# A change to a kernel

A Trainium2 kernel in raw Bass. Each change is traced through the code before it is run; then its result is given, and at the end why.

## The inputs

The reference program's inputs, by name, type and shape:

~~~text
x: float32 [32, 112, 320]
ctx_2048: float32 [32, 375, 512]
fside_S_0: float32 [112]
L0_xattn_Wq: float32 [320, 320]
L0_xattn_Wk: float32 [320, 512]
L0_xattn_Wv: float32 [320, 512]
L0_xattn_Wk_ip: float32 [320, 512]
L0_xattn_Wv_ip: float32 [320, 512]
L0_xattn_Wo: float32 [320, 320]
L0_xattn_bo: float32 [320]
L1_xattn_W_q: float32 [320, 320]
L1_xattn_W_k: float32 [512, 320]
L1_xattn_W_v: float32 [512, 320]
L1_xattn_W_k_ip: float32 [512, 320]
L1_xattn_W_v_ip: float32 [512, 320]
L1_xattn_W_out: float32 [320, 320]
L1_xattn_b_out: float32 [320]
~~~

## The kernel

This version passes the check below. Parts that the changes do not touch are left out, as marked.

~~~python
from contextlib import ExitStack
import concourse.bass as bass
from concourse import mybir
from concourse.alu_op_type import AluOpType as ALU
B, S, C, T, E = 32, 112, 320, 375, 512
H, D = 20, 16
TEXT0, TEXT1, NIP = 77, 371, 4
# ... lines 8 to 17 stand in the diff
HALVES = [(0, 12), (12, 20)]
MT = [(0, 0), (128, 0), (192, 64)]
NI = B * NIP
GO = [0, T - NIP, T - NIP + 243]
TEXT_TILE = 3
class Order:
    def __init__(self):
        self.stages, self.nth, self.many = [], {}, {}
        self.ring, self.slot, self.freed = {}, {}, {}
    def add(self, kind, *key):
        self.many[kind] = self.many.get(kind, 0) + 1
        self.nth[kind, key] = self.many[kind]
        self.stages.append((kind, key))
    def at(self, kind, *key):
        return self.nth[kind, key]
    def share(self, buffer, slots, what, signal, value):
        ends = self.ring.setdefault(buffer, [])
        self.slot[buffer, what] = len(ends) % slots
        self.freed[buffer, what] = ends[len(ends) - slots] if len(ends) >= slots else None
        ends.append((signal, value))
def stage_order():
    o = Order()
    later = []
    tile, uses = [0], [0]
    def in_bank(what, signal, value):
        o.share("R", 3, what, signal, value)
    def flush():
        now = later[:]
# ... lines 46 to 53 stand in the diff
        o.share("rem", 2, ("k", b, l, m), "k_low", o.at("k", b, l, m))
    def queries(b, l):
        o.add("q", b, l)
        in_bank(("q", b, l), "q_rem", o.at("q", b, l))
# ... lines 58 to 72 stand in the diff
        def next_tokens():
            if done[0] < len(vs):
# ... lines 75 to 77 left out
        yield
        for b, l, t in todo:
            if l is None:
# ... lines 81 to 97 stand in the diff
        todo = ((n, 0, 0), (b, 1, 0), (b, None, 0), (b, 1, 1), (b, None, 1), (b, 1, 2), (b, None, 2), (n, 0, 1), (n, 0, 2))
        tail = values([x for x in todo if x[0] < B])
        if n < B:
# ... lines 101 to 127 left out
    def scores(b, l, g):
        n = uses[0]
# ... lines 130 to 146 stand in the diff
            n = scores(b, 1, g) if g < NG else None
            if g:
                o.add("y", b, g - 1, prev)
                for j in range(3):
                    in_bank(("y", prev, j), "w_times_y", 3 * (o.many["y"] - 1) + j + 1)
            between(g, False)
# ... lines 153 to 167 stand in the diff
        o.add("o_mm", b, 0)
        in_bank(("o_mm", b, 0), "x_added", o.at("o_mm", b, 0))
        yield
        o.add("x1_T", b)
        in_bank(("x1_T", b), "x1_T_copied", o.at("x1_T", b))
        yield
# ... lines 174 to 179 stand in the diff
        in_bank(("ns_T", b), "ns_sum", o.at("ns_T", b))
        yield
# ... lines 182 to 307 left out
class Waiter:
    def __init__(self, engine):
        self.engine, self.passed = engine, {}
    def wait_ge(self, sem, value):
        if self.passed.get(sem.name, 0) < value:
            self.passed[sem.name] = value
            self.engine.wait_ge(sem, value)
class Steps:
    def __init__(self):
        self.n = 0
    def one(self):
# ... lines 319 to 325 stand in the diff
        def sb(name, shape, dt=fp32):
            return ctx.enter_context(nc.sbuf_tensor(name, shape, dt))
        def pb(name, shape, dt=fp32):
            return ctx.enter_context(nc.psum_tensor(name, shape, dt))
        def sem(name):
            return ctx.enter_context(nc.semaphore(name))
# ... lines 332 to 343 left out
        Qs = [sb(f"Qs{i}", [102, H, S], bf16) for i in range(2)]
        kst = [sb(f"kst{i}", [128, 3, T], bf16) for i in range(2)]
# ... lines 346 to 362 stand in the diff
        xT = sb("xT", [128, 3, 128])
        x1 = [sb(f"x1_{i}", [S, C]) for i in range(2)]
# ... lines 365 to 372 stand in the diff
        mrem = sb("mrem", [2 * H, S])
        ms = sb("ms", [2 * H, 3, S], bf16)
        sip = [sb(f"sip{i}", [S, H, NIP]) for i in range(2)]
        num = sb("num", [S, H, NIP])
        zs = sb("zs", [S, H])
# ... lines 378 to 387 left out
        ident = sb("ident_sb", [128, 128])
        sel = sb("sel_sb", [128, NG, 32])
        mip = sb("mip_sb", [128, 1])
# ... lines 391 to 399 left out
        ST = pb("ST", [128, 3, 512])
        PN = pb("PN", [128, 2, 512])
        PV, NS = PN[:, 0, :], PN[:, 1, :]
        R = [pb(f"R{i}", [128, 512]) for i in range(3)]
# ... lines 404 to 418 stand in the diff
            sem(n) for n in ("d_bound", "d_root", "fused", "fus_less", "ip_exp", "ip_weights", "ip_T", "ip_T_copied",
                             "ip_mm", "ip_added", "num_read"))
        o_T, o_T_copied, o_mm, x_added, x1_T, x1_T_copied = (
            sem(n) for n in ("o_T", "o_T_copied", "o_mm", "x_added", "x1_T", "x1_T_copied"))
        kip_mm, kip_hi, kip_rem, kip_mid, kip_low = (sem(n) for n in ("kip_mm", "kip_hi", "kip_rem", "kip_mid", "kip_low"))
        vip_mm, vip_copied, nip_mm, nip_max, nip_root, csq_made, ones_set, vbd_made = (
            sem(n) for n in ("vip_mm", "vip_copied", "nip_mm", "nip_max", "nip_root", "csq_made", "ones_set", "vbd_made"))
# ... lines 426 to 436 stand in the diff
        d_kr = [[sem(f"d_kr{l}{i}") for i in range(2)] for l in range(2)]
        d_qw = [sem(f"d_qw{i}") for i in range(2)]
        d_qr = [sem(f"d_qr{i}") for i in range(2)]
        d_m = [sem(f"d_m{i}") for i in range(2)]
        d_vw, d_v = sem("d_vw"), sem("d_v")
# ... lines 442 to 445 left out
        at, slot = o.at, o.slot
# ... lines 447 to 454 left out
        for (kind, key), n in o.nth.items():
# ... lines 456 to 458 left out
        for (kind, key), n in o.nth.items():
            if kind == "v_mm" and key[2] != TEXT_TILE:
                user_of_parts[key[3]] = n
        def free(w, buffer, what):
            if o.freed[buffer, what]:
                signal, value = o.freed[buffer, what]
                w.wait_ge(freed_by[signal], value)
        def parts_ready(j, b, l, t):
            return (parts_dve, at("parts_dve", b, l, t)) if ("parts_dve", (b, l, t)) in o.nth else (
# ... lines 468 to 485 stand in the diff
        def tensor(e):
            w = Waiter(e)
            for kind, key in o.stages:
# ... lines 489 to 491 left out
                elif kind == "k":
                    b, l, m = key
                    c0 = 256 if l is None else 128 * m
# ... lines 495 to 503 left out
                    else:
                        w.wait_ge(d_load["wk0"], 16)
                        for k in range(4):
                            e.matmul(r[:, 0:128], wk[0][:, k, c0:c0 + 128], c[:, k, 0:128], start=k == 0, stop=k == 3,
                                     skip_group_check=True)
                        w.wait_ge(d_load["wkip0"], 16)
                        for k in range(3):
                            e.matmul(r[:, TEXT0:T], wk[1][:, k, c0:c0 + 128], c[:, k, TEXT0:T], start=k == 0, stop=False,
                                     skip_group_check=True)
                        e.matmul(r[:, TEXT0:T], wk[1][:, 3, c0:c0 + 128], c[:, 3, TEXT0:T], start=False, stop=True,
                                 skip_group_check=True).then_inc(k_mm, 1)
# ... lines 515 to 585 left out
                elif kind == "s_max":
                    b, l, h0, wide = key
                    n, to = (3, ST) if wide else (2, PN)
# ... lines 589 to 606 left out
                elif kind == "scores":
# ... lines 608 to 611 left out
                    for u in range(3):
                        for h in range(GH):
                            if u < 2 or h < GH - 1:
                                e.matmul(ST[:, u, S * h:S * h + S], Ks[l][0:m, GH * g + h, 128 * u:128 * u + 128],
                                         Qs[l][0:m, GH * g + h, :], start=True, stop=True)
                    h = GH * g + GH - 1
                    e.matmul(ST[:, 2, S * GH - S:S * GH], Ks[l][0:m, h, 256:384], Qs[l][0:m, h, :], start=True,
# ... lines 619 to 645 stand in the diff
                    w.wait_ge(p_round, at("p_round", n))
                    for j in range(3):
                        free(w, "R", ("y", n, j))
                        r, nj = R[slot["R", ("y", n, j)]], ROWS[j]
                        for u in range(j + 1):
# ... lines 651 to 653 left out
                            if u < j:
                                e.matmul(r[0:nj, 0:QW], Gl[0:ROWS[u], q:q + nj], pr[0:ROWS[u], QW * u:QW * u + QW],
                                         start=False, stop=False)
                        e.matmul(r[0:nj, 0:QW], Gl[0:nj, GO[j]:GO[j] + nj], pr[0:nj, QW * j:QW * j + QW], start=False,
# ... lines 658 to 681 stand in the diff
                        free(w, "NS", ("ns", b))
                    for j in range(3):
                        w.wait_ge(w_times_y, 3 * (NG * b + g) + j + 1)
                        e.matmul(NS[32 * j:32 * j + 32, 0:QW], sel[0:ROWS[j], g, :],
                                 w2[n % 2][0:ROWS[j], QW * j:QW * j + QW], start=g == 0, stop=g == NG - 1,
                                 skip_group_check=True).then_inc(ns_mm, 1)
                elif kind == "o_T":
                    b, l = key
# ... lines 690 to 696 stand in the diff
                        e.transpose(r[0:128, S * k:S * k + S], o_sum[:, 128 * k:128 * k + 128], ident[0:S, 0:S])
                    e.transpose(r[0:64, 2 * S:3 * S], o_sum[:, 256:320], ident[0:S, 0:S]).then_inc(o_T, 1)
# ... lines 699 to 729 left out
                elif kind == "ip_mm":
                    b, = key
                    free(w, "R", ("ip_mm", b))
                    w.wait_ge(ip_T_copied, b + 1)
                    w.wait_ge(vbd_made, b + 1)
# ... lines 735 to 741 stand in the diff
                return e.scalar_tensor_tensor(out=to, in0=x, scalar=s, in1=y, op0=op0, op1=op1)
            def parts_sum(to, x):
                return e.tensor_reduce(to, x, X, ALU.add)
# ... lines 745 to 750 stand in the diff
                    j, n = nk[key], TEXT1 if l == 1 else T
                    i = slot["rem", ("k",) + key]
# ... lines 753 to 770 left out
                elif kind == "image_values":
# ... lines 772 to 776 left out
                    e.tensor_scalar(nv, R[slot["R", "image_norms"]][:, 0:NI], EPS2, None, ALU.max).then_inc(nip_max, 1)
                    w.wait_ge(nip_root, 1)
                    e.reciprocal(nv, nv).then_inc(dve_step, own.one())
                    w.wait_ge(dve_step, own.n)
                    e.tensor_scalar(nv, nv, 0.5, None, ALU.mult).then_inc(dve_step, own.one())
                    w.wait_ge(dve_step, own.n)
# ... lines 783 to 789 stand in the diff
                    w.wait_ge(wv_hi, at("weights", l))
                    tt(wvl[l][:], raw, wvh[l][:].bitcast(fp32), ALU.subtract).then_inc(wv_low, 1)
# ... lines 792 to 794 left out
                elif kind == "parts":
                    b, l, t, j, who = key
                    if who == "dve":
# ... lines 798 to 801 left out
                        if j >= 2:
                            w.wait_ge(v_mm, user_of_parts[j - 2])
# ... lines 804 to 816 stand in the diff
                    ps = R[slot["R", ("g", b, t)]][0:n, 128 * t:T]
                    w.wait_ge(g_hi, at("g", b, t))
# ... lines 819 to 822 left out
                elif kind == "q":
                    b, l = key
                    ps = R[slot["R", ("q",) + key]][:, 0:384].rearrange("p (m q) -> p m q", m=3)[:, :, 0:S]
# ... lines 826 to 832 left out
                elif kind == "s_max":
                    b, l, h0, wide = key
                    n, to = (3, ST) if wide else (2, PN)
# ... lines 836 to 841 left out
                    else:
# ... lines 843 to 845 left out
                        e.tensor_copy(sip[b % 2][:, h0:h0 + n, :], to[0:S, 0:n, TEXT1:T]).then_inc(s_max_read, 1)
                elif kind == "m_neg":
                    b, l = key
                    n, m_ = (2 * H, m0) if l == 0 else (H, m1)
                    i = at("m_neg", b, l)
# ... lines 851 to 865 stand in the diff
                    w.wait_ge(p_round, k)
                    if k > 2:
                        w.wait_ge(ns_mm, 3 * (k - 2))
                    if k > NG:
                        w.wait_ge(ns_T, (k - 1) // NG)
                    stt(w2[n % 2][:], p32[n % 2][:], 2.0, pr[:].bitcast(fp32), ALU.mult, ALU.subtract).then_inc(w_made, 1)
                elif kind == "y":
                    b, g, n = key
                    k = at("p_round", n)
                    for j in range(3):
                        nj = ROWS[j]
                        w.wait_ge(y_mm, 3 * (k - 1) + j + 1)
# ... lines 878 to 920 stand in the diff
                    w.wait_ge(o_mm, at("o_mm", b, l))
                    if l == 0:
# ... lines 923 to 925 left out
                        tt(x_[:], r[0:S, 0:C], xn[:], ALU.add).then_inc(x_added, 1)
                    else:
                        w.wait_ge(x1_T, b + 1)
                        tt(x_[:], r[0:S, 0:C], x_[:], ALU.add).then_inc(x_added, 1)
# ... lines 930 to 936 stand in the diff
                        "p (h j g) -> p g h j", j=3, g=32)[:, 0:NG]).then_inc(ns_sum, 1)
                    w.wait_ge(ns_sum, b + 1)
                    w.wait_ge(dve_step, own.n)
                    stt(d2[:].rearrange("p (g h) -> p g h", h=GH), zq[:].rearrange("p (g h) -> p g h", h=GH), EPS2 / 2,
                        by_g, ALU.mult, ALU.max).then_inc(d_bound, 1)
# ... lines 942 to 974 left out
        def scalar(e):
            w = Waiter(e)
            def copy(to, x, scale=1.0):
                return e.activation(to, x, ACT.Copy, scale=scale)
            for kind, key in o.stages:
# ... lines 980 to 1020 left out
                elif kind == "parts":
                    b, l, t, j, who = key
                    if who == "pool":
                        n = 119 if t == 2 else 128
                        w.wait_ge(d_ctx[b % 2], 16 * (b // 2 + 1))
                        if j >= 2:
                            w.wait_ge(v_mm, user_of_parts[j - 2])
                        copy(ch[j % 2][:, :, 0:n], cT[b % 2][:, :, 128 * t:128 * t + n]).then_inc(c_hi, 1)
                elif kind == "v":
                    b, l, t = key
# ... lines 1031 to 1052 stand in the diff
                    ps = R[slot["R", ("g", b, t)]][0:n, 128 * t:T]
# ... lines 1054 to 1076 stand in the diff
                    i = at("q", b, l)
                    w.wait_ge(q_mm, i)
                    if i > 1:
                        w.wait_ge(d_qw[q_before[key][1]], 48 * (q_before[key][0] + 1))
                    copy(qst[:, :, 0, :], ps, 0.25).then_inc(q_hi, 1)
                elif kind == "m_T":
# ... lines 1083 to 1089 left out
                    copy(ms[0:n, 0, :], r[0:n, 0:S]).then_inc(m_hi, 1)
                elif kind == "scores":
                    b, l, g, n = key
                    i = n % 2
# ... lines 1094 to 1106 stand in the diff
                    if k > 1:
                        w.wait_ge(y_mm, 3 * (k - 1))
                        w.wait_ge(w_made, k - 1)
                    e.activation(pr[:].rearrange("p (u q) -> p u q", u=3), ST[:, :, 0:QW], ACT.Exp).then_inc(p_round, 1)
# ... lines 1111 to 1150 left out
        def gpsimd(e):
            w, own = Waiter(e), Steps()
            def less(to, x, y):
                return e.tensor_tensor(to, x, y, ALU.subtract)
            for kind, key in o.stages:
                if kind == "start":
# ... lines 1157 to 1168 stand in the diff
                    w.wait_ge(d_load["small"], 48)
# ... lines 1170 to 1184 left out
                elif kind == "parts":
                    b, l, t, j, who = key
                    if who == "pool":
                        n = 119 if t == 2 else 128
# ... lines 1189 to 1215 stand in the diff
                    less(qst[:, :, 2, :], qrem[:], qst[:, :, 1, :]).then_inc(q_low, 1)
                elif kind == "m_split":
# ... lines 1218 to 1220 left out
                    less(mrem[0:n, :], mrem[0:n, :], ms[0:n, 0, :]).then_inc(pool_step, own.one())
                    w.wait_ge(pool_step, own.n)
# ... lines 1223 to 1235 stand in the diff
                    e.tensor_tensor(vbd[:], vbd[:], bmask[:], ALU.mult).then_inc(vbd_made, 1)
        def sync(e):
# ... lines 1238 to 1245 left out
            for kind, key in o.stages:
# ... lines 1247 to 1293 left out
                elif kind == "k":
                    b, l, m = key
                    j, c0 = nk[key], 256 if l is None else 128 * m
# ... lines 1297 to 1303 left out
                elif kind == "k_stack":
                    b, l, part = key
                    h0, h1 = HALVES[part]
# ... lines 1307 to 1350 left out
        pv_nth, s_nth, l_of, ready_nth, q_before, m_before = {}, {}, {}, {}, {}, {}
        firsts, rounds, q_last, m_last = 0, 0, None, None
        for kind, key in o.stages:
# ... lines 1354 to 1397 left out
    mip = np.ones((128, 1), np.float32)
# ... lines 1399 to 1427 left out
~~~

## The check

Each version is built for the chip and then run in the instruction-level simulator with its race detector on. The run must end, and the outputs must be finite and agree with the reference within bounds. A version can fail by a data race, a semaphore race, a deadlock, NaN or inf, wrong values, a read of memory that it has not written, or a refusal by the build. The simulator fills memory that was never written with NaN and refuses most reads of bytes that still belong to an earlier tile.

## Change 1, to the kernel above

~~~diff
--- before.py
+++ after.py
@@ -8,10 +8,10 @@
 KW = 384
 GH, NG = 4, 5
 QW = GH * S
-PADQ = 128 - S
+FV0, FV1 = D + 1, D + 1 + NIP
 ROWS = [128, 128, 115]
+PV_PARTS = [((0, 1), (2, 3), (4,)), ((0, 1, 2, 3), (4,))]
 EPS2 = 1e-24
-LOG_P = 8.317766166719343
 QPART = [0, 1, 2, 0, 1, 0]
 KPART = [0, 0, 0, 1, 1, 2]
 CT = [(0, 128), (128, 128), (256, 64)]
@@ -46,8 +46,6 @@
         later.clear()
         for stage in now:
             o.add(*stage)
-            if stage[0] == "g4_split":
-                later.append(("w4",) + stage[1:])
     def keys(b, l, m):
         o.add("k", b, l, m)
         in_bank(("k", b, l, m), "k_rem", o.at("k", b, l, m))
@@ -58,15 +56,11 @@
     def tokens(j, b, l, t, who):
         o.add("parts", b, l, t, j, who)
         o.add("parts_" + who, b, l, t)
-    def value_split(b, l, t):
-        o.add("v", b, l, t)
-        o.share("rem", 2, ("v", b, l, t), "v_low", o.at("v", b, l, t))
-        later.append(("v_rest", b, l, t))
     def text_values(b):
         o.add("v_mm", b, 0, TEXT_TILE, tile[0])
-        in_bank(("v", b, 0, TEXT_TILE), "v_whole", o.at("v_mm", b, 0, TEXT_TILE, tile[0]))
+        in_bank(("v", b, 0, TEXT_TILE), "v_copied", o.at("v_mm", b, 0, TEXT_TILE, tile[0]))
         flush()
-        value_split(b, 0, TEXT_TILE)
+        o.add("v", b, 0, TEXT_TILE)
     def values(todo):
         vs = [x for x in todo if x[1] is not None]
         done = [0]
@@ -81,17 +75,17 @@
                 o.add("g", b, t)
                 in_bank(("g", b, t), "g_lo", o.at("g", b, t))
                 if t == 2:
-                    later.append(("g4_split", b))
+                    later.append(("w4", b))
                 if t == 2 and b + 2 < B:
                     o.add("ctx", b + 2, "act")
             else:
                 j = tile[0]
                 tile[0] += 1
                 o.add("v_mm", b, l, t, j)
-                in_bank(("v", b, l, t), "v_whole", o.at("v_mm", b, l, t, j))
+                in_bank(("v", b, l, t), "v_copied", o.at("v_mm", b, l, t, j))
                 next_tokens()
                 flush()
-                value_split(b, l, t)
+                o.add("v", b, l, t)
             yield
     def ahead(b):
         n = b + 1
@@ -130,17 +124,22 @@
         uses[0] += 1
         o.add("scores", b, l, g, n)
         if l == 0:
-            o.share("ST", 1, ("scores", n), "p_hi", n + 1)
+            o.share("ST", 1, ("scores", n), "p_whole", n + 1)
         return n
     def groups0(b, between):
         prev = None
         for g in range(NG + 1):
             n = scores(b, 0, g) if g < NG else None
             between(g)
+            if g in (3, 5):
+                turn(b, 0, g // 2 - 1)
             if g:
                 o.add("pv0", b, g - 1, prev)
-                o.share("PV", 1, ("pv", prev), "pv_read", o.many.get("pv0", 0) + o.many.get("pv1", 0))
+                o.share("PV", 1, ("pv", prev), "pv_read", prev + 1)
             prev = n
+    def turn(b, l, part):
+        o.add("pvT", b, l, part)
+        in_bank(("pvT", b, l, part), "pvT_read", o.at("pvT", b, l, part))
     def groups1(b, between):
         prev = None
         for g in range(NG + 1):
@@ -153,15 +152,19 @@
             if n is not None:
                 o.add("p_round", n)
                 o.share("ST", 1, ("scores", n), "p_round", o.at("p_round", n))
+            if g == 5:
+                turn(b, 1, 0)
             if g:
                 o.add("pv1", b, g - 1, prev)
-                o.share("PV", 1, ("pv", prev), "pv_read", o.many.get("pv0", 0) + o.many.get("pv1", 0))
+                o.share("PV", 1, ("pv", prev), "pv_read", prev + 1)
                 o.add("ns", b, g - 1, prev)
                 if g == 1:
                     o.share("NS", 1, ("ns", b), "ns_read", b + 1)
             between(g, True)
             prev = n
     def finish0(b):
+        turn(b, 0, 2)
+        yield
         o.add("o_T", b, 0)
         in_bank(("o_T", b, 0), "o_T_copied", o.at("o_T", b, 0))
         yield
@@ -174,6 +177,7 @@
         queries(b, 1)
     def finish1(b):
         o.add("v_ip", b)
+        turn(b, 1, 1)
         o.add("ns_copy", b)
         yield
         o.add("ns_T", b)
@@ -319,7 +323,7 @@
         self.n += 1
         return 1
 def xattn_two_layers(nc, a, out):
-    fp32, f32r, bf16, fp16 = mybir.dt.float32, mybir.dt.float32r, mybir.dt.bfloat16, mybir.dt.float16
+    fp32, f32r, bf16 = mybir.dt.float32, mybir.dt.float32r, mybir.dt.bfloat16
     ACT, X = mybir.ActivationFunctionType, mybir.AxisListType.X
     ctx = ExitStack()
     with ctx:
@@ -346,17 +350,14 @@
         rem = [sb(f"rem{i}", [128, T]) for i in range(2)]
         qst = sb("qst", [128, 3, 3, S], bf16)
         qrem = sb("qrem", [128, 3, S])
-        V0t = sb("V0t", [TEXT0, H, 49], bf16)
-        V0 = sb("V0", [128, 3, H, 49], bf16)
-        V1 = sb("V1", [128, 3, H, 61], bf16)
+        V0t = sb("V0t", [TEXT0, H, FV0])
+        V0 = sb("V0", [128, 3, H, FV0])
+        V1 = sb("V1", [128, 3, H, FV1])
         g4 = sb("g4", [128, 3, NIP])
-        g4r = sb("g4r", [128, 3, NIP])
-        g4s = sb("g4s", [128, 3, 3, NIP], bf16)
         Gh = sb("Gh", [128, 729], f32r)
         Gl = sb("Gl", [128, 729], f32r)
         p32 = [sb(f"p32_{i}", [128, 3 * QW]) for i in range(2)]
-        ph = [sb(f"ph_{i}", [128, 3 * QW + PADQ], fp16) for i in range(2)]
-        pl = [sb(f"pl_{i}", [128, 3 * QW + PADQ], fp16) for i in range(2)]
+        pvt = [sb("pvt0", [128, NG, 2 * S]), sb("pvt1", [128, NG, S])]
         pr = sb("pr", [128, 3 * QW], f32r)
         w2 = [sb(f"w2_{i}", [128, 3 * QW]) for i in range(2)]
         xn = sb("xn", [S, C])
@@ -365,8 +366,8 @@
         x1T = sb("x1T", [128, 3, 128])
         oT = x1T[:, :, 0:S]
         o_sum = sb("o", [S, C])
-        acc = [sb(f"acc{i}", [S, 2 * GH, D]) for i in range(2)]
-        rz = sb("rz", [S, 2 * GH])
+        acc = sb("acc", [S, 4 * GH, D])
+        rz = sb("rz", [S, 4 * GH])
         m0 = sb("m0", [S, 2 * H])
         m1 = sb("m1", [S, H])
         mn = sb("mn", [S, 2 * H])
@@ -404,15 +405,13 @@
         k_mm, k_hi, k_rem, k_mid, k_mid_act, k_low, k_ready = (
             sem(n) for n in ("k_mm", "k_hi", "k_rem", "k_mid", "k_mid_act", "k_low", "k_ready"))
         q_mm, q_hi, q_rem, q_mid, q_low = (sem(n) for n in ("q_mm", "q_hi", "q_rem", "q_mid", "q_low"))
-        v_mm, v_whole, v_sub, v_sub_dve, v_mid, v_low = (
-            sem(n) for n in ("v_mm", "v_whole", "v_sub", "v_sub_dve", "v_mid", "v_low"))
+        v_mm, v_copied = (sem(n) for n in ("v_mm", "v_copied"))
         c_hi, parts_dve, parts_pool = (sem(n) for n in ("c_hi", "parts_dve", "parts_pool"))
-        g_mm, g_hi, g_lo, g4_hi, g4_low, w4_copied = (sem(n) for n in ("g_mm", "g_hi", "g_lo", "g4_hi", "g4_low", "w4_copied"))
+        g_mm, g_hi, g_lo, w4_copied = (sem(n) for n in ("g_mm", "g_hi", "g_lo", "w4_copied"))
         s_max_mm, s_max_read, m_neg, m_T, m_hi, m_low = (
             sem(n) for n in ("s_max_mm", "s_max_read", "m_neg", "m_T", "m_hi", "m_low"))
-        s_mm, p_whole, p_hi, p_low, p_low_first, p_round, w_made = (
-            sem(n) for n in ("s_mm", "p_whole", "p_hi", "p_low", "p_low_first", "p_round", "w_made"))
-        pv_mm, pv_read, o_added = (sem(n) for n in ("pv_mm", "pv_read", "o_added"))
+        s_mm, p_whole, p_round, w_made = (sem(n) for n in ("s_mm", "p_whole", "p_round", "w_made"))
+        pv_mm, pv_read, pvT, pvT_read, o_added = (sem(n) for n in ("pv_mm", "pv_read", "pvT", "pvT_read", "o_added"))
         y_mm, w_times_y, ns_mm, ns_read, ns_T, ns_sum = (
             sem(n) for n in ("y_mm", "w_times_y", "ns_mm", "ns_read", "ns_T", "ns_sum"))
         d_bound, d_root, fused, fus_less, ip_exp, ip_weights, ip_T, ip_T_copied, ip_mm, ip_added, num_read = (
@@ -426,11 +425,11 @@
         pads_set, pool_set, oT_ones, v_mask, wv_hi, wv_low = (
             sem(n) for n in ("pads_set", "pool_set", "oT_ones", "v_mask", "wv_hi", "wv_low"))
         act_step, dve_step, pool_step = (sem(n) for n in ("act_step", "dve_step", "pool_step"))
-        freed_by = {"k_rem": k_rem, "k_low": k_low, "q_rem": q_rem, "v_whole": v_whole, "v_low": v_low, "g_lo": g_lo,
+        freed_by = {"k_rem": k_rem, "k_low": k_low, "q_rem": q_rem, "v_copied": v_copied, "g_lo": g_lo,
                     "m_hi": m_hi, "w_times_y": w_times_y, "o_T_copied": o_T_copied, "x_added": x_added,
                     "x1_T_copied": x1_T_copied, "ns_sum": ns_sum, "ip_T_copied": ip_T_copied, "ip_added": ip_added,
                     "kip_rem": kip_rem, "vip_copied": vip_copied, "nip_max": nip_max, "s_max_read": s_max_read,
-                    "p_hi": p_hi, "p_round": p_round, "pv_read": pv_read, "ns_read": ns_read}
+                    "p_whole": p_whole, "p_round": p_round, "pv_read": pv_read, "pvT_read": pvT_read, "ns_read": ns_read}
         d_ctx = [sem(f"d_ctx{i}") for i in range(2)]
         d_x, d_xn = sem("d_x"), sem("d_xn")
         d_kw = [[sem(f"d_kw{l}{i}") for i in range(2)] for l in range(2)]
@@ -468,18 +467,11 @@
                 parts_pool, at("parts_pool", b, l, t))
         def rows(name):
             return a[name].rearrange("(k e) c -> e k c", e=128)
-        def early(l, t):
-            return l == 0 and t in (0, TEXT_TILE)
         def v_place(l, t):
             if t == TEXT_TILE:
                 return V0t, TEXT0
             n = (119 if l == 0 else 115) if t == 2 else 128
             return (V0 if l == 0 else V1)[0:n, t], n
-        early_nth, late_nth = {}, {}
-        for kind, key in o.stages:
-            if kind == "v":
-                which = early_nth if early(*key[1:]) else late_nth
-                which[key] = len(which) + 1
         k_odd = {}
         for key, j in nk.items():
             k_odd[key] = sum(1 for i in nk.values() if i <= j and i % 2 == j % 2)
@@ -619,27 +611,33 @@
                              stop=True).then_inc(s_mm, 1)
                 elif kind == "pv0":
                     b, g, n = key
-                    i = n % 2
-                    w.wait_ge(v_low, at("v", b, 0, 2))
-                    w.wait_ge(p_hi, n + 1)
-                    w.wait_ge(p_low, n + 1)
-                    w.wait_ge(p_low_first, l_of[n][1])
+                    p = p32[n % 2]
+                    w.wait_ge(v_copied, at("v", b, 0, 2))
+                    w.wait_ge(p_whole, n + 1)
                     free(w, "PV", ("pv", n))
-                    for h in range(GH):
-                        hh = GH * g + h
-                        for c in range(2):
-                            for u in ((0,) if c == 0 else (0, 1, 2)):
-                                k = TEXT0 if c == 0 else 119 if u == 2 else 128
-                                v = V0t[0:k, hh, :] if c == 0 else V0[0:k, u, hh, :]
-                                q0, v0 = QW * u + S * h, 98 * h + 49 * c
-                                e.matmul(PV[:, v0:v0 + 49], ph[i][0:k, q0:q0 + 128], v, start=h == 0 and c == 0,
-                                         stop=False, skip_group_check=True)
-                                if h < GH - 1 or c == 0 or u < 2:
-                                    e.matmul(PV[:, v0:v0 + 49], pl[i][0:k, q0:q0 + 128], v, start=False, stop=False,
-                                             skip_group_check=True)
-                    q0, v0 = QW * 2 + S * (GH - 1), 98 * (GH - 1) + 49
-                    e.matmul(PV[:, v0:v0 + 49], pl[i][0:119, q0:q0 + 128], V0[0:119, 2, GH * g + GH - 1, :], start=False,
-                             stop=True, skip_group_check=True).then_inc(pv_mm, 1)
+                    for u in range(-1, 3):
+                        k = TEXT0 if u < 0 else 119 if u == 2 else 128
+                        for h in range(GH):
+                            hh, q0 = GH * g + h, QW * max(u, 0) + S * h
+                            v, c = (V0t[0:k, hh, :], 0) if u < 0 else (V0[0:k, u, hh, :], S)
+                            if u < 2 or h < GH - 1:
+                                e.matmul(PV[32 * h:32 * h + FV0, c:c + S], v, p[0:k, q0:q0 + S], start=u < 0, stop=u == 2,
+                                         skip_group_check=True)
+                    h = GH - 1
+                    e.matmul(PV[32 * h:32 * h + FV0, S:2 * S], V0[0:119, 2, GH * g + h, :],
+                             p[0:119, 2 * QW + S * h:2 * QW + S * h + S], start=False, stop=True,
+                             skip_group_check=True).then_inc(pv_mm, 1)
+                elif kind == "pvT":
+                    b, l, part = key
+                    r = R[slot["R", ("pvT",) + key]]
+                    free(w, "R", ("pvT",) + key)
+                    groups = PV_PARTS[l][part]
+                    w.wait_ge(pv_read, s_nth[b, l, groups[-1]])
+                    blocks = [(g, S * c) for g in groups for c in range(2 - l)]
+                    for i, (g, c) in enumerate(blocks[:-1]):
+                        e.transpose(r[0:S, 128 * i:128 * i + 128], pvt[l][:, g, c:c + S], ident[:])
+                    i, (g, c) = len(blocks) - 1, blocks[-1]
+                    e.transpose(r[0:S, 128 * i:128 * i + 128], pvt[l][:, g, c:c + S], ident[:]).then_inc(pvT, 1)
                 elif kind == "y":
                     b, g, n = key
                     w.wait_ge(g_lo, at("g", b, 2))
@@ -658,24 +656,21 @@
                                  stop=True).then_inc(y_mm, 1)
                 elif kind == "pv1":
                     b, g, n = key
-                    i = n % 2
-                    w.wait_ge(v_low, at("v", b, 1, 2))
-                    w.wait_ge(w4_copied, 3 * (b + 1))
-                    w.wait_ge(p_hi, n + 1)
-                    w.wait_ge(p_low, n + 1)
+                    p = p32[n % 2]
+                    w.wait_ge(v_copied, at("v", b, 1, 2))
+                    w.wait_ge(w4_copied, b + 1)
+                    w.wait_ge(p_whole, n + 1)
                     free(w, "PV", ("pv", n))
-                    for h in range(GH):
-                        hh = GH * g + h
-                        for u in range(3):
-                            q0 = QW * u + S * h
-                            e.matmul(PV[:, 61 * h:61 * h + 61], ph[i][0:ROWS[u], q0:q0 + 128], V1[0:ROWS[u], u, hh, :],
-                                     start=h == 0 and u == 0, stop=False, skip_group_check=True)
-                            if h < GH - 1 or u < 2:
-                                e.matmul(PV[:, 61 * h:61 * h + 61], pl[i][0:ROWS[u], q0:q0 + 128],
-                                         V1[0:ROWS[u], u, hh, :], start=False, stop=False, skip_group_check=True)
-                    q0 = QW * 2 + S * (GH - 1)
-                    e.matmul(PV[:, 183:244], pl[i][0:115, q0:q0 + 128], V1[0:115, 2, GH * g + GH - 1, :], start=False,
-                             stop=True, skip_group_check=True).then_inc(pv_mm, 1)
+                    for u in range(3):
+                        for h in range(GH):
+                            if u < 2 or h < GH - 1:
+                                e.matmul(PV[32 * h:32 * h + FV1, 0:S], V1[0:ROWS[u], u, GH * g + h, :],
+                                         p[0:ROWS[u], QW * u + S * h:QW * u + S * h + S], start=u == 0, stop=u == 2,
+                                         skip_group_check=True)
+                    h = GH - 1
+                    e.matmul(PV[32 * h:32 * h + FV1, 0:S], V1[0:115, 2, GH * g + h, :],
+                             p[0:115, 2 * QW + S * h:2 * QW + S * h + S], start=False, stop=True,
+                             skip_group_check=True).then_inc(pv_mm, 1)
                 elif kind == "ns":
                     b, g, n = key
                     if g == 0:
@@ -690,7 +685,7 @@
                     r = R[slot["R", ("o_T", b, l)]]
                     free(w, "R", ("o_T", b, l))
                     if l == 0:
-                        w.wait_ge(o_added, pv_nth["pv0", b])
+                        w.wait_ge(o_added, 3 * (b + 1))
                     else:
                         w.wait_ge(ip_added, b + 1)
                     for k in range(2):
@@ -735,7 +730,6 @@
                     e.matmul(R[slot["R", ("ip_mm", b)]][0:S, 0:C], prT[:], vbd[:], start=True, stop=True).then_inc(ip_mm, 1)
         def vector(e):
             w, own = Waiter(e), Steps()
-            early_o = [0]
             def tt(to, x, y, op):
                 return e.tensor_tensor(to, x, y, op)
             def stt(to, x, s, y, op0, op1):
@@ -745,6 +739,7 @@
             for kind, key in o.stages:
                 if kind == "start":
                     w.wait_ge(pool_set, 1)
+                    e.memset(PV, 0.0)
                     e.memset(x1T[64:65, 2, :], 1.0).then_inc(oT_ones, 1)
                 elif kind == "k":
                     b, l, m = key
@@ -783,7 +778,7 @@
                 elif kind == "v_mask":
                     w.wait_ge(d_load["mip"], 16)
                     w.wait_ge(pads_set, 2)
-                    e.tensor_copy(V0[:, 0, :, 48:49], mip[:].unsqueeze(1).to_broadcast([128, H, 1])).then_inc(v_mask, 1)
+                    e.tensor_copy(V0[:, 0, :, D:FV0], mip[:].unsqueeze(1).to_broadcast([128, H, 1])).then_inc(v_mask, 1)
                 elif kind == "weights":
                     l, = key
                     raw = (wkip, wvip, wv0raw)[l]
@@ -804,13 +799,6 @@
                         e.tensor_copy(h, c).then_inc(dve_step, own.one())
                         w.wait_ge(dve_step, own.n)
                         tt(lo, c, h.bitcast(fp32), ALU.subtract).then_inc(parts_dve, 1)
-                elif kind == "v":
-                    b, l, t = key
-                    if early(l, t):
-                        to, n = v_place(l, t)
-                        rv = rem[slot["rem", ("v",) + key]][0:n, 0:C].rearrange("p (h d) -> p h d", d=D)
-                        w.wait_ge(v_whole, at("v", *key))
-                        tt(rv, rv, to[:, :, 0:D], ALU.subtract).then_inc(v_sub_dve, 1)
                 elif kind == "g":
                     b, t = key
                     n, gw, q = ROWS[t], T - 128 * t - NIP, GO[t]
@@ -851,15 +839,7 @@
                     w.wait_ge(s_max_read, 8 * i)
                     if i > 1:
                         w.wait_ge(m_T, i - 1)
-                    e.tensor_scalar(mn[:, 0:n], m_[:], -1.0, LOG_P, ALU.mult, ALU.add).then_inc(m_neg, 1)
-                elif kind == "scores":
-                    b, l, g, n = key
-                    i = n % 2
-                    if l == 0:
-                        w.wait_ge(p_hi, n + 1)
-                        if n >= 2:
-                            w.wait_ge(pv_mm, n - 1)
-                        tt(pl[i][:, 0:QW], p32[i][:, 0:QW], ph[i][:, 0:QW], ALU.subtract).then_inc(p_low_first, 1)
+                    e.tensor_scalar(mn[:, 0:n], m_[:], -1.0, None, ALU.mult).then_inc(m_neg, 1)
                 elif kind == "p_round":
                     n, = key
                     k = at("p_round", n)
@@ -878,43 +858,41 @@
                         w.wait_ge(w_made, k)
                         wj = w2[n % 2][0:nj, QW * j:QW * j + QW]
                         tt(wj, R[slot["R", ("y", n, j)]][0:nj, 0:QW], wj, ALU.mult).then_inc(w_times_y, 1)
-                elif kind == "pv0":
-                    b, g, n = key
-                    ps = PV[0:S, 0:98 * GH].rearrange("p (c f) -> p c f", f=49)
-                    w.wait_ge(pv_mm, n + 1)
-                    if n:
-                        w.wait_ge(o_added, n)
-                    e.reciprocal(rz[:].unsqueeze(2), ps[:, :, 48:49])
-                    parts_sum(acc[0][:], ps[:, :, 0:48].rearrange("p c (f d) -> p c d f", d=D)).then_inc(pv_read, 1)
-                    w.wait_ge(pv_read, n + 1)
-                    tt(acc[1][:], acc[0][:], rz[:].unsqueeze(2).to_broadcast([S, 2 * GH, D]), ALU.mult).then_inc(
-                        dve_step, own.one())
-                    w.wait_ge(dve_step, own.n)
-                    if b:
-                        w.wait_ge(o_T, at("o_T", b - 1, 0))
-                    if b >= 2:
-                        w.wait_ge(o_T, at("o_T", b - 2, 1))
-                    a2 = acc[1][:].rearrange("p (h c) d -> p c h d", c=2)
-                    tt(o_sum[:, 64 * g:64 * g + 64].rearrange("p (h d) -> p h d", d=D), a2[:, 0], a2[:, 1],
-                       ALU.add).then_inc(o_added, 1)
-                elif kind == "pv1":
-                    b, g, n = key
-                    ps = PV[0:S, 0:61 * GH].rearrange("p (c f) -> p c f", f=61)
-                    h0 = GH * g
-                    w.wait_ge(pv_mm, n + 1)
-                    if b:
-                        w.wait_ge(num_read, b)
-                        w.wait_ge(o_T, at("o_T", b - 1, 1))
-                    w.wait_ge(o_T, at("o_T", min(b + 1, B - 1), 0))
-                    w.wait_ge(o_added, n)
-                    e.tensor_copy(zs[:, h0:h0 + GH].unsqueeze(2), ps[:, :, 48:49])
-                    e.reciprocal(rz[:, 0:GH].unsqueeze(2), ps[:, :, 48:49])
-                    parts_sum(acc[0][:, 0:GH, :], ps[:, :, 0:48].rearrange("p c (f d) -> p c d f", d=D))
-                    parts_sum(num[:, h0:h0 + GH, :], ps[:, :, 49:61].rearrange("p c (f d) -> p c d f", d=NIP)).then_inc(
-                        pv_read, 1)
-                    w.wait_ge(pv_read, n + 1)
-                    tt(o_sum[:, 64 * g:64 * g + 64].rearrange("p (h d) -> p h d", d=D), acc[0][:, 0:GH, :],
-                       rz[:, 0:GH].unsqueeze(2).to_broadcast([S, GH, D]), ALU.mult).then_inc(o_added, 1)
+                elif kind == "pvT":
+                    b, l, part = key
+                    nb, i = len(PV_PARTS[l][part]) * GH * (2 - l), at("pvT", *key)
+                    ps = R[slot["R", ("pvT",) + key]][0:S, 0:32 * nb].rearrange("p (x f) -> p x f", f=32)
+                    z = rz[:, 0:nb].unsqueeze(2)
+                    w.wait_ge(pvT, i)
+                    if i > 1:
+                        w.wait_ge(pvT_read, i - 1)
+                    if l == 0:
+                        c0 = 128 * part
+                        if 3 * b + part:
+                            w.wait_ge(o_added, 3 * b + part)
+                        if b:
+                            w.wait_ge(o_T, at("o_T", b - 1, 0))
+                        if b >= 2:
+                            w.wait_ge(o_T, at("o_T", b - 2, 1))
+                        e.reciprocal(z, ps[:, :, D:D + 1]).then_inc(dve_step, own.one())
+                        w.wait_ge(dve_step, own.n)
+                        tt(acc[:, 0:nb, :], ps[:, :, 0:D], z.to_broadcast([S, nb, D]), ALU.mult).then_inc(pvT_read, 1)
+                        w.wait_ge(pvT_read, i)
+                        halves = acc[:, 0:nb, :].rearrange("p (g c h) d -> p g c (h d)", c=2, h=GH)
+                        tt(o_sum[:, c0:c0 + D * nb // 2].rearrange("p (g f) -> p g f", f=GH * D), halves[:, :, 0, :],
+                           halves[:, :, 1, :], ALU.add).then_inc(o_added, 1)
+                    else:
+                        h0 = 4 * GH * part
+                        if b:
+                            w.wait_ge(num_read, b)
+                            w.wait_ge(o_T, at("o_T", b - 1, 1))
+                        w.wait_ge(o_T, at("o_T", min(b + 1, B - 1), 0))
+                        e.reciprocal(z, ps[:, :, D:D + 1]).then_inc(dve_step, own.one())
+                        e.tensor_copy(zs[:, h0:h0 + nb].unsqueeze(2), ps[:, :, D:D + 1])
+                        e.tensor_copy(num[:, h0:h0 + nb, :], ps[:, :, D + 1:FV1])
+                        w.wait_ge(dve_step, own.n)
+                        tt(o_sum[:, D * h0:D * h0 + D * nb].rearrange("p (h d) -> p h d", d=D), ps[:, :, 0:D],
+                           z.to_broadcast([S, nb, D]), ALU.mult).then_inc(pvT_read, 1)
                 elif kind == "o_mm":
                     b, l = key
                     r, x_ = R[slot["R", ("o_mm", b, l)]], x1[b % 2]
@@ -930,7 +908,7 @@
                 elif kind == "ns_T":
                     b, = key
                     by_g = dsum[:].rearrange("p (g h) -> p g h", h=GH)
-                    w.wait_ge(o_added, pv_nth["pv1", b])
+                    w.wait_ge(pvT_read, at("pvT", b, 1, 1))
                     tt(zq[:], zs[:], zs[:], ALU.mult).then_inc(dve_step, own.one())
                     w.wait_ge(ns_T, b + 1)
                     parts_sum(by_g, R[slot["R", ("ns_T", b)]][0:S, 0:384].rearrange(
@@ -1031,22 +1009,10 @@
                     to, n = v_place(l, t)
                     scale = mip[:, 0:1] if l == 0 and t == 0 else 1.0
                     ps = R[slot["R", ("v",) + key]][0:n, 0:C].rearrange("p (h d) -> p h d", d=D)
-                    rv = rem[slot["rem", ("v",) + key]][0:n, 0:C].rearrange("p (h d) -> p h d", d=D)
                     w.wait_ge(v_mm, at("v", *key))
                     if b:
                         w.wait_ge(pv_mm, pv_nth["pv1" if l else "pv0", b - 1])
-                    free(w, "rem", ("v",) + key)
-                    copy(rv, ps, scale)
-                    copy(to[:, :, 0:D], ps, scale).then_inc(v_whole, 1)
-                elif kind == "v_rest":
-                    b, l, t = key
-                    to, n = v_place(l, t)
-                    rv = rem[slot["rem", ("v",) + key]][0:n, 0:C].rearrange("p (h d) -> p h d", d=D)
-                    if early(l, t):
-                        w.wait_ge(v_sub_dve, early_nth[key])
-                    else:
-                        w.wait_ge(v_sub, late_nth[key])
-                    copy(to[:, :, D:2 * D], rv).then_inc(v_mid, 1)
+                    copy(to[:, :, 0:D], ps, scale).then_inc(v_copied, 1)
                 elif kind == "g":
                     b, t = key
                     n, gw, q = ROWS[t], T - 128 * t - NIP, GO[t]
@@ -1054,23 +1020,17 @@
                     w.wait_ge(g_mm, at("g", b, t))
                     if b:
                         w.wait_ge(y_mm, 3 * NG * b)
-                        w.wait_ge(g4_hi, b)
+                        w.wait_ge(w4_copied, b)
                     copy(Gh[0:n, q:q + n], ps[:, 0:n], 0.5)
                     if gw > n:
                         copy(Gh[0:n, q + n:q + gw], ps[:, n:gw])
                     copy(g4[0:n, t, :], ps[:, gw:gw + NIP]).then_inc(g_hi, 1)
-                elif kind == "g4_split":
+                elif kind == "w4":
                     b, = key
                     w.wait_ge(g_hi, at("g", b, 2))
                     if b:
-                        w.wait_ge(w4_copied, 3 * b)
-                    copy(g4s[:, :, 0, :], g4[:]).then_inc(g4_hi, 1)
-                elif kind == "w4":
-                    b, = key
-                    w.wait_ge(g4_low, b + 1)
-                    for u in range(3):
-                        copy(V1[:, u, :, 49:61], g4s[:, u, :, :].rearrange("p a n -> p (a n)").unsqueeze(1).to_broadcast(
-                            [128, H, 12])).then_inc(w4_copied, 1)
+                        w.wait_ge(pv_mm, pv_nth["pv1", b - 1])
+                    copy(V1[:, :, :, D + 1:FV1], g4[:].unsqueeze(2).to_broadcast([128, 3, H, NIP])).then_inc(w4_copied, 1)
                 elif kind == "q":
                     b, l = key
                     ps = R[slot["R", ("q",) + key]][:, 0:384].rearrange("p (m q) -> p m q", m=3)[:, :, 0:S]
@@ -1094,13 +1054,18 @@
                     st = ST[:, :, 0:QW]
                     w.wait_ge(s_mm, n + 1)
                     if n >= 2:
-                        w.wait_ge(p_low, n - 1)
-                        if n - 2 in l_of:
-                            w.wait_ge(p_low_first if l_of[n - 2][0] == 0 else w_made, l_of[n - 2][1])
+                        w.wait_ge(pv_mm, n - 1)
+                        if l_of[n - 2][0] == 1:
+                            w.wait_ge(w_made, l_of[n - 2][1])
                     e.activation(p32[i][:].rearrange("p (u q) -> p u q", u=3), st, ACT.Exp).then_inc(p_whole, 1)
-                    if n >= 2:
-                        w.wait_ge(pv_mm, n - 1)
-                    e.activation(ph[i][:, 0:3 * QW].rearrange("p (u q) -> p u q", u=3), st, ACT.Exp).then_inc(p_hi, 1)
+                elif kind in ("pv0", "pv1"):
+                    b, g, n = key
+                    l = int(kind == "pv1")
+                    part = [g in groups for groups in PV_PARTS[l]].index(True)
+                    w.wait_ge(pv_mm, n + 1)
+                    if b:
+                        w.wait_ge(pvT, at("pvT", b - 1, l, part))
+                    copy(pvt[l][:, g, :], PV[:, 0:(2 - l) * S]).then_inc(pv_read, 1)
                 elif kind == "p_round":
                     n, = key
                     k = at("p_round", n)
@@ -1157,12 +1122,9 @@
                     for t_ in Ks:
                         k_pads = e.memset(t_[:, :, 360:KW], 0.0)
                     k_pads.then_inc(pads_set, 1)
-                    e.memset(V0t[:, :, 48:49], 1.0)
-                    e.memset(V0[:, 1:3, :, 48:49], 1.0).then_inc(pads_set, 1)
-                    e.memset(V1[:, :, :, 48:49], 1.0)
-                    for i in range(2):
-                        e.memset(ph[i][:, :], 0.0)
-                        e.memset(pl[i][:, :], 0.0)
+                    e.memset(V0t[:, :, D:FV0], 1.0)
+                    e.memset(V0[:, 1:3, :, D:FV0], 1.0).then_inc(pads_set, 1)
+                    e.memset(V1[:, :, :, D:D + 1], 1.0)
                     e.memset(g4[:], 0.0)
                     e.memset(x1T[:], 0.0).then_inc(pool_set, 1)
                 elif kind == "weights_done":
@@ -1189,27 +1151,6 @@
                         w.wait_ge(c_hi, at("parts_pool", b, l, t))
                         less(cl[j % 2][:, :, 0:n], cT[b % 2][:, :, 128 * t:128 * t + n],
                              ch[j % 2][:, :, 0:n].bitcast(fp32)).then_inc(parts_pool, 1)
-                elif kind == "v":
-                    b, l, t = key
-                    if not early(l, t):
-                        to, n = v_place(l, t)
-                        rv = rem[slot["rem", ("v",) + key]][0:n, 0:C].rearrange("p (h d) -> p h d", d=D)
-                        w.wait_ge(v_whole, at("v", *key))
-                        less(rv, rv, to[:, :, 0:D]).then_inc(v_sub, 1)
-                elif kind == "v_rest":
-                    b, l, t = key
-                    to, n = v_place(l, t)
-                    rv = rem[slot["rem", ("v",) + key]][0:n, 0:C].rearrange("p (h d) -> p h d", d=D)
-                    w.wait_ge(v_mid, at("v_rest", *key))
-                    less(to[:, :, 2 * D:3 * D], rv, to[:, :, D:2 * D]).then_inc(v_low, 1)
-                elif kind == "g4_split":
-                    b, = key
-                    w.wait_ge(g4_hi, b + 1)
-                    less(g4r[:], g4[:], g4s[:, :, 0, :]).then_inc(pool_step, own.one())
-                    w.wait_ge(pool_step, own.n)
-                    e.tensor_copy(g4s[:, :, 1, :], g4r[:]).then_inc(pool_step, own.one())
-                    w.wait_ge(pool_step, own.n)
-                    less(g4s[:, :, 2, :], g4r[:], g4s[:, :, 1, :]).then_inc(g4_low, 1)
                 elif kind == "q":
                     i = at("q", *key)
                     w.wait_ge(q_mid, i)
@@ -1223,13 +1164,6 @@
                     e.tensor_copy(ms[0:n, 1, :], mrem[0:n, :]).then_inc(pool_step, own.one())
                     w.wait_ge(pool_step, own.n)
                     less(ms[0:n, 2, :], mrem[0:n, :], ms[0:n, 1, :]).then_inc(m_low, 1)
-                elif kind == "scores":
-                    b, l, g, n = key
-                    i, c = n % 2, QW if l == 0 else 0
-                    w.wait_ge(p_hi, n + 1)
-                    if n >= 2:
-                        w.wait_ge(pv_mm, n - 1)
-                    less(pl[i][:, c:3 * QW], p32[i][:, c:3 * QW], ph[i][:, c:3 * QW]).then_inc(p_low, 1)
                 elif kind == "v_ip":
                     b, = key
                     w.wait_ge(d_v, 16 * (b + 1))
~~~

### Trace

1. The diff, in order.
- Constants: `PADQ` and `LOG_P` go; `FV0, FV1` = 17, 21 and `PV_PARTS` arrive.
- Stages: `value_split`, `v_rest` and `g4_split` go; `w4` is put straight into `later`; R users of `v` are freed by `v_copied`.
- `scores` in layer 0 frees ST at `p_whole`; PV is freed at `pv_read` = prev + 1; `turn` adds `pvT` stages with an R slot.
- Buffers: V0t, V0 and V1 become fp32; `ph`, `pl`, `g4r`, `g4s` go; `pvt` is new; `acc` and `rz` change shape.
- Semaphores: the split ones go; `v_copied`, `pvT`, `pvT_read` are new.
- Tensor: `pv0`/`pv1` put V stationary and write PV at partitions 32h; `pvT` transposes; `o_T` waits `o_added` 3(b+1).
- Vector: memset of PV, the V0 mask at `D:FV0`, `m_neg` without LOG_P, the `pvT` arithmetic, and `ns_T` waiting on `pvT_read`.
- Scalar: one V copy, one `w4`, and PV copied to `pvt`.
- Gpsimd: fewer memsets, split work removed.

2. Stage order of the turns. In `groups0`, pv0 of group g-1 is added in trip g. Trip 3 gives part 3//2-1 = 0, groups (0,1), added in trips 1 and 2. Trip 5 gives part 1, groups (2,3), added in trips 3 and 4. `finish0` gives part 2, group 4, added at the end of trip 5. In `groups1`, trip 5 turns groups 0 to 3, the last added in trip 4, and `finish1` turns group 4. Each turn follows its producers.

3. Do the pv matmuls accumulate correctly? In layer 0, u = -1 writes columns 0:112 with `start=u < 0` true, for h = 0..3 at partitions 0, 32, 64, 96. Columns 112:224 never get a start. By the Trainium skill's PSUM page, a start clears the whole 2 KiB bank over the written quadrants, so u = -1 for head h also clears columns 112:224 of quadrant h. Then u = 0 finds clear bits and overwrites, while u = 1 and 2 add. No later start touches the quadrant within the group. In layer 1, `start=u == 0` comes once per quadrant. The skipped call (u = 2, h = 3) is issued after the loop with the increment. Each quadrant belongs to one head, so this closes.

4. Operand shapes. The stationary is V[0:k, ·, hh, :], k×17 or k×21 in fp32; the moving operand is k×112 in fp32. Output rows 32h..32h+16 (or +20) fit one quadrant, and the largest is 116. Rows k are 77, 128, 128, 119, or ROWS. Starts at 0/32/64/96 are legal column tiles. V rows below k are copied by `to[:, :, 0:D]`. Column 16 is set by the memsets of V0t, V0[:,1:3] and V1, and by the mask copy for V0[:,0].

5. Does scalar read PSUM rows that no one wrote? `copy(pvt[l][:, g, :], PV[:, 0:(2 - l) * S])` takes all 128 partitions, while matmuls write only 17 or 21 of every 32. Vector's `e.memset(PV, 0.0)` is its first work after `pool_set`. s_max later writes finite scores into rows 0:112 of the same bank. The transpose puts the spare rows' finite leftovers only in columns 17..31 (21..31) of a block, which vector never selects. For this to hold the memset must precede PE's first PN use. Vector is a strict FIFO; its later k work increments `k_rem`, from which `k_low`, the loaded Ks and the first scores descend. That closes it.

6. PV bank ownership. PE waits `free(w, "PV", ("pv", n))`, whose value is now prev + 1. `pv_read` is incremented once per pv by scalar, and pv stages follow n, so the count after pv n is n + 1. Scalar waits `pv_mm` n + 1 before reading. Vector no longer reads PV for pv. The s_max share lines are left out; their end signal `s_max_read` remains in `freed_by`.

7. p32 reuse. Scalar at use n waits `pv_mm` n-1, meaning pv of use n-2 has finished, and `w_made` if that use was layer 1. Removed readers were the `pl` subtractions. The guard `n - 2 in l_of` is gone. Old `pv0` indexed `l_of[n][1]` for every layer-0 n, and layer-1 entries carry the `w_made` count; the fill itself is left out. For n = 2 the test reads `l_of[0]`, a layer-0 entry. ST may be released at `p_whole`, since that is the only layer-0 read; layer 1 still releases at `p_round`, later on the same FIFO.

8. `pvt` reuse. Scalar for b ≥ 1 waits `pvT` at (b-1, l, part), the transposes that read the same group. PE's transposes wait `pv_read` at `s_nth[b, l, groups[-1]]`. The assignment of `s_nth` is left out; by analogy with `pv_nth`, which serves as a completion count in `w.wait_ge(pv_mm, pv_nth[...])`, it should be n + 1, but that is not printed. It remains a small uncertainty.

9. Transposes. Layer 0 part 0 has blocks (0,0),(0,112),(1,0),(1,112): four at 128 columns is 512, exactly one bank. Part 2 has two blocks. Layer 1 part 0 has four and part 1 has one. Input [128, 112] with ident [128, 128] gives [112, 128], the same form as o_T. They are fp32, so pairing of narrow elements does not arise, and none accumulates.

10. Vector indexing. nb = 2·4·2 = 16, and 32·16 = 512 columns read as (x, 32) with x = (g, c, h). `acc` has 16 rows. `halves` gives [112, 2, 2, 64]; text and image halves are added into o_sum 0:128. Part 1 goes to 128:256, and part 2 with nb = 8 to 256:320. Layer 1 part 0 has nb = 16, columns 0:256, and part 1 has h0 = 16, nb = 4, columns 256:320. All 320 columns are filled and all 20 heads reach `zs` and `num`. Each product has one PSUM input and one SBUF input, which is legal.

11. Same-engine hazards on vector. `rz` write to read: `dve_step`. `rz` overwrite: `pvT_read` i-1. `acc` write to add: `pvT_read` i. `acc` overwrite: `o_added` 3b + part, which is the number of earlier layer-0 parts. `zs` and `num` overwrite: `num_read` b. `ns_T` waits `pvT_read` of (b, 1, 1), incremented after the zs copies in FIFO order. o_sum is protected by the same o_T waits as before. PE's o_T waits 3(b+1), which matches three increments per b, the last at finish0.

12. Does some wait point forward? `pvT` waits name copies of earlier stages. R slots wait `pvT_read`, `w_times_y` or other ends of earlier stages. Vector's waits on o_T now sit later in the order than at the old first pv. Scalar's w4 waits pv1 of b-1, but V1's tile (b,1,0) on scalar already waited for that before g(b,2). w4 needs one flush rather than two; (n,0,1) supplies it. The tail flush lines are left out, but they had to emit the longer old chain. No cycle appears.

13. w4 and g4. g4 is zeroed in full, so rows 115..127 of t = 2 are defined. The copy has free dims 3, 20, 4. `w4_copied` rises once per b, and both its waits use b or b+1. g4 is overwritten after `w4_copied` b.

14. Values. Dropping LOG_P removes a common factor from p; the ratios o = sum/z and num against zs² and ns keep their meaning, and each softmax sum is at least about one. fp32 replaces the fp16 and bf16 splits, so accuracy should hold. Space shrinks: ph and pl release 10,880 bytes, pvt adds 6,720, and V tiles get smaller.

15. Weighing. No fault is established. The riskiest new access is scalar's full-height PV read, closed by `e.memset(PV, 0.0)` with vector's FIFO; next is the unseen `s_nth` value. The forecast is a pass.

Verdict before the run: it passes the check (chance of passing: 82 in 100).

### Result

The version passed the check. It also gave the right result on a Trainium2 chip.

## Why change 1 passed

A near version failed with a data race:

~~~text
RaceCondition: Single-core race (core 0)
WRITE(rz) without proper synchronization with prior op READ(rz) which is DVE instruction #164, but this WRITE is only synchronized with DVE instructions through #161.
Prior Instruction I-21876 : DVE TensorTensor wait:S[dve_step]>=15 out=[dt.float32@o_set:[[320, 112], [1, 256]]] in=[dt.float32@R2_set:[[512, 112], [32, 16], [1, 16]], dt.float32@rz_set:[[16, 112], [1, 16], [0, 16]]] op=AluOpType.mult  update:S[pvT_read]++1
Current Instruction I-21878 : DVE Reciprocal wait:S[pvT]>=8 out=[dt.float32@rz_set:[[16, 112], [1, 4]]] in=[dt.float32@R0_set+16:[[512, 112], [32, 4]]]  update:S[dve_step]++1
~~~

From that version to this one:

~~~diff
--- before.py
+++ after.py
@@ -865,6 +865,10 @@
                     z = rz[:, 0:nb].unsqueeze(2)
                     w.wait_ge(pvT, i)
+                    if i > 1:
+                        w.wait_ge(pvT_read, i - 1)
                     if l == 0:
                         c0 = 128 * part
+                        if 3 * b + part:
+                            w.wait_ge(o_added, 3 * b + part)
                         if b:
                             w.wait_ge(o_T, at("o_T", b - 1, 0))
~~~

The easiest place to break was `rz`, one buffer that every `pvT` stage on vector overwrites with a reciprocal after the previous stage's multiply has read it. The printed line that holds it is `if i > 1:` with `w.wait_ge(pvT_read, i - 1)`. The multiply carries `.then_inc(pvT_read, 1)`, so the next reciprocal starts only after that read is done.

The near version lacks this wait. Its message names the pair: a multiply over 16 blocks reading `rz`, with update `pvT_read`, then a Reciprocal writing 4 values after only `pvT>=8`. Sixteen then four are the layer 1 parts, groups (0,1,2,3) and (4,). The second is i = 8, so the missing wait is `pvT_read` 7.

Layer 0 waits `pvT_read` i before its add, so inside that layer the multiply is already observed. Layer 1 has no such wait, which is why the pair appears there.

The other added wait, `o_added` 3b + part, guards `acc`, which the layer 0 add reads. The message does not concern it, and no run removes it alone.

The rule comes from the message: vector program order does not count as synchronisation. The vector engine page agrees in part, stating that the DRAIN is no data-visibility fence for a same-engine read after write; it does not measure this write after read.

The trace in hindsight. Step 11 decided it: "`rz` overwrite: `pvT_read` i-1" names the very access and wait that the near version lacked, though step 15 ranked the PV memset as riskiest instead. Steps 5, 6, 8 and 12 leaned on left-out lines: the vector `k` body and s_max matmuls, the PV share for s_max, how `s_nth` is filled, and the tail flush. The pass shows that the checker found no unwritten read of PV, no wrong `s_nth` order and no deadlock in the tail. The chip result was also right. The chain in step 5 from the memset to the first PN write remains likely rather than shown in print.

To carry over. When a change makes one scratch buffer serve successive stages on the vector engine, look for a wait or an explicit drain that covers the last reader before each overwrite, separately for the read in every branch, since a wait inside one branch (here layer 0) does not cover the other's read.
